# A change to a kernel

A Trainium2 kernel in raw Bass. Each change is traced through the code before it is run; then its result is given, and at the end why.

## The inputs

From the reference program:

~~~python
kernel_name = 'mk_decoder_preln_d1_seqx_r4_887ef1'
~~~

The reference program's inputs, by name, type and shape:

~~~text
x: float32 [8, 112, 512]
ctx_512: float32 [8, 375, 128]
L0_attn_Wq: float32 [512, 512]
L0_attn_Wk: float32 [128, 512]
L0_attn_Wv: float32 [128, 512]
L0_attn_Wp: float32 [512, 512]
L0_xattn_Wq: float32 [2048, 512]
L0_xattn_w_kc_q: float32 [16, 128, 384]
L0_xattn_w_kc_kv: float32 [16, 128, 128]
L0_xattn_W_qr: float32 [16, 384, 64]
L0_xattn_W_kr: float32 [16, 128, 64]
L0_xattn_Wo: float32 [512, 2048]
L0_ffn_gate: float32 [8, 512]
L0_ffn_expert_bias: float32 [8]
L0_ffn_w1: float32 [8, 256, 512]
L0_ffn_w2: float32 [8, 512, 256]
L0_ffn_w3: float32 [8, 256, 512]
L0_ffn_shared_w1: float32 [256, 512]
L0_ffn_shared_w2: float32 [512, 256]
L0_ffn_shared_w3: float32 [256, 512]
~~~

## The kernel

This version passes the check below. Parts that the changes do not touch are left out, as marked.

~~~python
from contextlib import ExitStack
from dataclasses import dataclass
import concourse.bass as bass
from concourse import mybir
F32 = mybir.dt.float32
F32R = mybir.dt.float32r
BF16 = mybir.dt.bfloat16
F16 = mybir.dt.float16
I32 = mybir.dt.int32
U32 = mybir.dt.uint32
ALU = mybir.AluOpType
ACT = mybir.ActivationFunctionType
X = mybir.AxisListType.X
B, T, C = 8, 112, 512
# ... lines 15 to 21 left out
L, LC = 375, 3
LP = L // LC
# ... lines 24 to 26 left out
HALF = B // 2
# ... lines 28 to 34 left out
ROW = C + 32
# ... lines 36 to 41 left out
def wait(eng, sem, value):
    if not (isinstance(value, int) and value <= 0):
        eng.wait_ge(sem, value)
# ... lines 45 to 48 left out
class Chain:
    def __init__(self, eng, sem):
        self.eng, self.sem, self.base, self.n = eng, sem, 0, 0
    def loop(self, base):
        self.base, self.n = base, 0
    def link(self, ins):
        self.n += 1
        ins.then_inc(self.sem, 1)
        self.eng.wait_ge(self.sem, self.base + self.n)
# ... lines 58 to 69 left out
def norm_scales(eng, own, norm, bs, steps=rsqrt_steps):
# ... lines 71 to 80 left out
def rsqrt(dve, link, var, y, t, y_i, var_i, steps=rsqrt_steps):
# ... lines 82 to 109 left out
def pick(dve, own, r, bias):
# ... lines 111 to 115 left out
    dve.wait_ge(own.sem, own.base + own.n)
# ... lines 117 to 119 left out
    dve.wait_ge(own.sem, own.base + own.n)
def mark(dve, own, r, iota, both_ready):
# ... lines 122 to 126 left out
    dve.wait_ge(own.sem, own.base + own.n)
# ... lines 128 to 159 left out
def build(nc, a, out):
    with ExitStack() as keep:
# ... lines 162 to 166 left out
        x_all = sb("x_all", [128, B, C])
        x_sb = x_all[0:T, :, :]
# ... lines 169 to 180 left out
        kept.update((name, sb(name, [T, EXPERTS])) for name in ("first", "limit", "jump"))
        kept.update(fxn_ready=sem("fxn_ready"), ends=sb("ends", [1, 2, EXPERTS]), shift=sb("shift_a", *ROUTE_SHAPES["weight"]))
# ... lines 183 to 187 left out
        kvn_dram = nc.dram_tensor("kvn_dram", (B, LP, LC, XD), F32).ap()
        kvt_dram = nc.dram_tensor("kvt_dram", (B, 128, 2, LE), F32).ap()
        aw_dram = nc.dram_tensor("aw_dram", (PAIRS, 128, C), F32).ap()
        slots_dram = nc.dram_tensor("slots_dram", (BLOCKS * 128, ROW), BF16).ap()
# ... lines 192 to 196 left out
        dve_chain = sem("dve_chain")
# ... lines 198 to 200 left out
        with ExitStack() as ctx:
            w13, w2, rows_a, spent = attention(nc, a, sem, sb, ctx, ident, x_all, x_sb, xn2_hl, w_raw, p_raw, mask, stats_all, ow_dram, kvn_dram, kvt_dram, aw_dram,
                      sw_raw, sw_hl, sd_raw, sd_hl, dve_chain, chain_end, slots_dram, done_dram, w13_dram, w2_dram, w_cast, rows_laid,
                      norm, small, kept, both_ready, rows_ready, s_ps, gu_done, norm0_ready, w_loaded)
        sb("shared_room", [128, 6 * KC * HID])
        experts(nc, a, sem, sb, ident, x_sb, xn2_hl, sw_hl, sd_hl, stats_all, dve_chain, chain_end, slots_dram, done_dram, w13_dram, w2_dram,
                w_cast, xg_late, norm, small, kept, both_ready, rows_ready, rows_a, s_ps, gu_done, norm0_ready, w_loaded, w13, w2, spent, out)
def attention(nc, a, sem, sb, ctx, ident, x_all, x_sb, xn2_hl, w_raw, p_raw, mask, stats_all, ow_dram, kvn_dram, kvt_dram, aw_dram,
              sw_raw, sw_hl, sd_raw, sd_hl, dve_chain, chain_end, slots_dram, done_dram, w13_dram, w2_dram, w_cast, rows_laid,
# ... lines 210 to 216 left out
    OT = 8 * T
    TILES = OT // 128
    ATILES = 4
    SLOTS = 9
    PSCALE = 2.0 ** 15
    PIECE = 128 - T
    OWN = T - (HALF - 1) * PIECE
# ... lines 224 to 227 left out
    def tile(name, shape, dt=F32):
        return sb(name, shape, dt, ctx)
# ... lines 230 to 240 left out
    with ExitStack() as room:
# ... lines 242 to 245 left out
        ctx_raw, kvn_sb = pairs("ctx_raw", [LP, LC, XD], F32, room), pairs("kvn_sb", [LP, LC, XD], F32, room)
        kcos, ksin, rot_t = (sb(name, [LP, LC, XD], F32, room) for name in ("kcos", "ksin", "rot_t"))
        kvn_sq, kvt_hl = sb("kvn_sq", [LP, 2, LC, XD], F32, room), sb("kvt_hl", [128, 2, LE], F32R, room)
# ... lines 249 to 260 left out
    qt_hl = tile("qt_hl", [128, 2, HALF, OT], F32R)
# ... lines 262 to 268 left out
    def context_tiles(s):
        kvr.append(tile(f"kvr{s}", [LP, LC * XD]))
        kvn.append(tile(f"kvn{s}", [LP, 2, LC * XD], F16))
# ... lines 272 to 285 left out
    ow.update((p, tile(f"ow{p}", [128, 2, 2, C], F16)) for p in (4, 5))
    with ExitStack() as room:
        sb("rows_gap", [128, ROWS_AT], BF16, room)
# ... lines 289 to 295 stand in the diff
    context_tiles(3)
    kvt.append(tile("kvt3", [128, 2, LE], F32R))
    xprob.update((z, tile(f"xprob{z}", [128, LE])) for z in range(7, SLOTS))
# ... lines 299 to 318 left out
    scale, rest, orest = tile("scale", [128, B + 1]), tile("rest", [128, B + 1]), tile("orest", [128, B])
    back, edge = tile("back", [128, B]), tile("edge", [128, 2])
    nmax, esum, erec = tile("nmax", [128, SLOTS]), tile("esum", [128, SLOTS]), tile("erec", [128, SLOTS])
    f_ps = [ctx.enter_context(nc.psum_tensor(f"f_ps{z}", [128, 512], F32)) for z in range(2)]
    b_ps = [ctx.enter_context(nc.psum_tensor(f"k_ps{z}", [128, 512], F32)) for z in range(2)]
    turn_ps = (f_ps[0][:, :], f_ps[1][:, :], s_ps[:, 3])
    c_ps, o_ps = b_ps
# ... lines 326 to 359 left out
    def cols(bank, rows=128):
        return bank[0:rows, 0:HT].rearrange("p (k t) -> p k t", k=KC)
# ... lines 362 to 370 left out
    xpv_done, xc_high, xc_low = sem("xpv_done"), sem("xc_high"), sem("xc_low")
    out_done, x_added = sem("xout_done"), sem("x_added")
# ... lines 373 to 404 left out
    def gives(m):
        return m % HALF == 0 and m < HALF * SHARED_TURNS
    def takes(m):
        return m % HALF > 0 and 0 <= m < HALF * SHARED_TURNS
# ... lines 409 to 414 stand in the diff
        return HALF * (n // (HALF * OCTS)) + n % HALF + 1
    def use(n, name):
        return sum(len(ring(m)) for m in range(n)) + ring(n).index(name)
# ... lines 418 to 421 left out
    def turned_cols(part):
        return slice(0, ATILES * 128) if part == "A" else slice(ATILES * 128, OT)
# ... lines 424 to 429 left out
    def batch(n):
        return HALF * (n // (HALF * OCTS)) + n % HALF
    with nc.Block() as block:
        @block.sync
        def _(sp):
# ... lines 435 to 460 left out
            def lent(half, z):
                b = HALF * half
                return x_all[OWN + z * PIECE:OWN + (z + 1) * PIECE, b, :], x_all[T:128, b + z + 1, :]
            def lend_tokens(half):
                for z in range(HALF - 1):
# ... lines 466 to 472 stand in the diff
            load_x(0)
            sp.dma_start(ident[:, :], a["ident"]).then_inc(const_loaded, 16)
# ... lines 475 to 536 left out
            for u in range(TURNS):
# ... lines 538 to 553 left out
                if u == 1:
                    sp.wait_ge(blank_ready, 2)
                    rows = slots_dram.rearrange("(j p) c -> p j c", p=128)
                    sp.dma_start(rows[:, :, 0:C], blank[:, :].bitcast(BF16).unsqueeze(1).broadcast_to([128, BLOCKS, C])).then_inc(rows_laid, 16)
                    sp.dma_start(rows[:, :, C:ROW].bitcast(I32), spare[:, :, :]).then_inc(rows_laid, 16)
# ... lines 559 to 580 left out
        def _(pe):
# ... lines 582 to 585 left out
            def scores_weight(p):
                pe.wait_ge(raw_m_loaded, 16 * p + 16)
                wait(pe, s_shifted, p)
# ... lines 589 to 612 left out
            def turn_context(b):
                pe.wait_ge(rot_done, b + 1)
                pe.wait_ge(b_copied, 2 * b + 1)
                for c in range(LC):
                    mm = pe.transpose(s_ps[:, 1, c * LP:(c + 1) * LP], kvn_sb[b % 2][:, c, :], ident[0:LP, 0:LP])
                mm.then_inc(kt_done, 1)
            def turn_x(i, q):
                pe.wait_ge(xn_ready, 2 * i + q + 1)
                wait(pe, qkt_copied, 4 * i)
# ... lines 622 to 667 left out
            def turn_probs(i, q):
                c = 2 * (i - 1) + q
                pe.wait_ge(p_ready, c + 1)
                if q == 0:
                    wait(pe, x2_low, c)
# ... lines 673 to 720 left out
            def x_take(n, name):
                wait(pe, emptied, use(n, name) - 2)
# ... lines 723 to 746 left out
            def x_scores(n, k):
# ... lines 748 to 753 left out
                wait(pe, xexp_done, g - 2)
                if (n, k) == (0, 1):
                    pe.wait_ge(scaled, 1)
                rows = slice(k * 128, (k + 1) * 128)
                mm3(pe, s_bank(n, k)[:, 0:LE], (qt_hl[:, 0, s, rows], qt_hl[:, 1, s, rows]),
# ... lines 759 to 767 left out
                    mm = pe.transpose(bank[0:LP, j * 128:(j + 1) * 128], xprob[slot(n - 1, k)][:, c * LP:(c + 1) * LP],
                                      ident[:, :])
                mm.then_inc(filled, 1)
# ... lines 771 to 777 stand in the diff
                    pe.wait_ge(kvn_low, kvn_count(n - 1))
                kv = kvn[(n - 1) % HALF]
                tok = slice(q * HT, (q + 1) * HT)
                for c in range(LC):
                    pe.wait_ge(emptied, use(n, f"{'AB'[q]}{c}") + 1)
                    mm = mm3(pe, c_ps[:, 0:HT], (kv[:, 0, c * XD:(c + 1) * XD], kv[:, 1, c * XD:(c + 1) * XD]),
                             (pt_hl[:, c, 0, tok], pt_hl[:, c, 1, tok]), start=(c == 0), stop=(c == LC - 1))
                mm.then_inc(xpv_done, 1)
            def x_project(m, i):
                if m < 0:
                    return
                q = i // 2
# ... lines 790 to 798 stand in the diff
                if gives(m):
                    mm = head_pair(p, q, i, m in (0, HALF))
                else:
                    for j in range(2):
# ... lines 803 to 805 left out
                        mm = mm3(pe, o_ps[0:rows, :], (ctx_hl[q][:, 0, h, 0:rows], ctx_hl[q][:, 1, h, 0:rows]),
                                 (ow[p][:, 0, j, :], ow[p][:, 1, j, :]), start=(i == 0 and j == 0), stop=(i == 3 and j == 1))
                mm.then_inc(out_done, 1)
            def head_pair(p, q, i, fresh):
                if p >= EARLY and fresh:
                    pe.wait_ge(ow_late, low_count(p, 1))
                for w, (x, y) in enumerate(((0, 0), (0, 1), (1, 0))):
                    for j in range(2):
                        mm = pe.matmul(o_ps[j * OWN:(j + 1) * OWN, :], ctx_hl[q][:, x, 2 * (i % 2) + j, 0:OWN], ow[p][:, y, j, :],
# ... lines 815 to 1014 left out
        def _(act):
            def x_high(i, q):
                act.wait_ge(xt_done, 2 * i + q + 1)
                act.copy(xt_hl[q][:, 0], cols(f_ps[q])).then_inc(xt_high, 1)
            def copy_v(i, q):
                b = 2 * i + q
                act.wait_ge(qkv_done, 2 * b + 2)
                wait(act, pv_done, b - 3)
                act.copy(v_sb[b % 4][:, :, :],
                         f_ps[1][0:T, 128:256].rearrange("p (g d) -> p g d", g=GROUPS)).then_inc(v_copied, 1)
            def copy_qk(i, q):
                for bank, dst in ((0, qt), (1, kt)):
                    act.wait_ge(qkt_done, 2 * (2 * i + q) + bank + 1)
                    wait(act, s_done, 2 * i + q)
                    act.copy(dst[:, :, :], cols(f_ps[bank])).then_inc(qkt_copied, 1)
            def exp(i, q):
                act.wait_ge(s_shifted, 2 * i + q + 1)
                act.activation(prob[q][:, :, :, :], prob[q][:, :, :, :], ACT.Exp, scale=SCALE).then_inc(s_exp, 1)
            def copy_probs(i, q):
                c = 2 * (i - 1) + q
                wait(act, pv_done, c)
                for j in range(PER):
                    act.wait_ge(pt_done, 4 * c + j + 1)
                    act.copy(probt[:, j],
                             b_ps[(j + q) % 2][0:T, 0:HT].rearrange("p (g t) -> p g t", g=GROUPS)).then_inc(pt_copied, 1)
            def heads_high(i, q):
                act.wait_ge(pv_done, 2 * (i - 1) + q + 1)
                act.copy(ot_hl[q][:, 0], cols(b_ps[q])).then_inc(ot_high, 1)
            def x2_part_high(i, q):
                c = 2 * (i - 1) + q
                act.wait_ge(x2t_done, c + 1)
                act.copy(x2_part(0, c), cols(b_ps[q])).then_inc(x2_high, 1)
            def copy_scores_weight(p):
                act.wait_ge(mt_done, p + 1)
                wait(act, tm_done, p)
                act.copy(mt_sb[:, :], s_ps[:, 0, 0:XK]).then_inc(mt_copied, 1)
            def copy_out_weight(p, i):
                if i == 0:
                    wait(act, b_stored, 16 * p)
                    wait(act, osq_done, p)
                act.wait_ge(b_done, 2 * p + i + 1)
                act.copy(bw_sb[:, i, :], s_ps[:, 1 + i, :]).then_inc(b_copied, 1)
            def copy_turned_scores_weight(p):
                act.wait_ge(tm_done, p + 1)
                act.copy(m_sb[:, :], s_ps[:, 0, 128:256]).then_inc(m_copied, 1)
            def copy_turned_query_weight(p):
                act.wait_ge(ta_done, p + 1)
                wait(act, a_stored, 16 * p)
                act.copy(aw_sb[:, :], s_ps[:, 0, :]).then_inc(a_ready, 1)
            def copy_query_weight(p):
                act.wait_ge(at_done, p + 1)
                wait(act, ta_done, p)
                act.copy(at_sb[:, :], s_ps[:, 3, :]).then_inc(at_copied, 1)
# ... lines 1068 to 1075 left out
            def context_turned_high(b):
                act.wait_ge(kt_done, b + 1)
                wait(act, kvt_stored, 16 * b)
                act.copy(kvt_hl[:, 0, 0:L], s_ps[:, 1, 0:L]).then_inc(kvt_high, 1)
            def high(n, name, dst, src):
                act.wait_ge(filled, use(n, name) + 1)
                act.copy(dst, src).then_inc(high_copied, 1)
# ... lines 1083 to 1095 left out
            def x_probs_high(n, part, c):
                if n:
                    name = f"{part}{c}"
                    act.wait_ge(filled, use(n, name) + 1)
                    act.activation(pt_hl[:, c, 0, turned_cols(part)], bank_of(n, name)[0:LP, 0:width(part)], ACT.Copy,
                                   scale=PSCALE).then_inc(high_copied, 1)
            def x_context_high(n, q):
                if n:
# ... lines 1104 to 1115 stand in the diff
                act.activation(xprob[z][:, 0:L], s_bank(n, k)[:, 0:L], ACT.Exp, bias=nmax[:, z:z + 1],
                               accum_out=esum[:, z:z + 1]).then_inc(xexp_done, 1)
            def x_query_weights_high(u, i):
                if u < TURNS:
                    act.wait_ge(qw_loaded[i], 32 * u + 32)
                    act.copy(qw[:, i, 0, :], qw_raw[:, i, 1, :]).then_inc(qw_high, 1)
# ... lines 1122 to 1124 left out
            def out_weights_high(p):
                if p < EARLY:
                    act.wait_ge(ow_scaled, p + 1)
                    act.copy(ow[p][:, 0], ow_raw[p % 2][:, :, :]).then_inc(ow_high, 1)
                else:
                    act.wait_ge(ow_loaded[p % 2], 16 * (p // 2) + 16)
                    act.activation(ow[p][:, 0], ow_raw[p % 2][:, :, :], ACT.Copy, scale=scale[:, B:B + 1]).then_inc(ow_high, 1)
            def context_split_high(n):
                half, s, m = n // (HALF * OCTS), n % HALF, batch(n)
# ... lines 1134 to 1139 left out
                act.activation(kvn[s][:, 0, :], kvr[s][:, :], ACT.Copy, scale=scale[0:LP, m:m + 1]).then_inc(kvn_high, 1)
            def shared_high(part):
                act.wait_ge(sw_loaded if part else sd_loaded, 16)
                act.copy(SHARED[part][1], SHARED[part][0]).then_inc(sh_high, 1)
            def tokens_high(b):
# ... lines 1145 to 1147 left out
                act.copy(xt0[:, :, :], cols(bank_of(n, name)))
                act.copy(x2_part(0, b), cols(bank_of(n, name))).then_inc(high_copied, 1)
            def second_high(b):
                name = f"X{b}"
                act.wait_ge(filled, use(AT[name], name) + 1)
                act.copy(x2_part(0, b), cols(bank_of(AT[name], name))).then_inc(high_copied, 1)
            def score_exp(b):
# ... lines 1155 to 1157 left out
                act.activation(bank[0:T, EXPERTS:2 * EXPERTS], bank[0:T, 0:EXPERTS], ACT.Exp, scale=-1.0).then_inc(high_copied, 1)
            def lay_first_rows():
                act.wait_ge(both_ready, 2)
                for b in range(HALF):
                    for r in range(IN_ATTENTION[b]):
                        act.activation(rows_a[:, b, r, 0:C], x_sb[:, b, :], ACT.Identity, bias=kept["shift"][:, r, b:b + 1],
                                       scale=kept["weight"][:, r, b:b + 1]).then_inc(rows_ready, 1)
# ... lines 1165 to 1204 left out
            def later_step(n):
# ... lines 1206 to 1212 left out
                x_probs_high(n, "B", 0)
                exps(n, 3)
                if s >= 2:
# ... lines 1216 to 1221 stand in the diff
                weights_high(HIGH_AFTER, n, "B1")
                exps(n, 5)
# ... lines 1224 to 1234 left out
            def last_step(n):
                for c in range(LC):
# ... lines 1237 to 1244 left out
            for k in range(KC):
                if k % 2 == 0:
                    act.wait_ge(wqkv_loaded[k // 2], 16)
                act.copy(wqkv_hl[:, 0, k, :], w_raw[:, k, :]).then_inc(wqkv_high, 1)
# ... lines 1249 to 1251 left out
            for i in range(ROUNDS):
# ... lines 1253 to 1301 left out
                if i == 0:
                    act.wait_ge(wp_loaded, 16)
                    act.copy(wp_hl[:, 0], p_raw[:, :, :]).then_inc(wp_high, 1)
# ... lines 1305 to 1336 left out
        def _(dve):
            own = Chain(dve, dve_chain)
            def layernorm(b0, dst, ready):
                dve.wait_ge(x1_added, b0 + 2)
                for q in range(2):
                    dve.bn_stats(stats[:, q, :], x_sb[:, b0 + q, :]).then_inc(dve_chain, 1)
                own.n += 2
                dve.wait_ge(dve_chain, own.base + own.n)
                for q in range(2):
                    dve.bn_aggr(var[:, q, :], stats[:, q, :]).then_inc(dve_chain, 1)
                own.n += 2
                dve.wait_ge(dve_chain, own.base + own.n)
                own.link(dve.tensor_copy(vv[:, :], var[:, :, 1]))
                rsqrt(dve, own.link, vv[:, :], rstd[:, :], newt[:, :], rstd[:, :].bitcast(I32), vv[:, :].bitcast(I32))
                wait(dve, x2t_done, b0)
                for q in range(2):
                    dve.tensor_scalar(dst[q][:, :], x_sb[:, b0 + q, :], var[:, q, 0:1], rstd[:, q:q + 1],
                                      ALU.subtract, ALU.mult).then_inc(ready, 1)
            def first_stats(b0, b1):
                for b in range(b0, b1):
                    if b % 2 == 0:
                        dve.wait_ge(x_loaded[b // 2], 16)
                    dve.bn_stats(stats_all[:, b, :], x_sb[:, b, :]).then_inc(dve_chain, 1)
                    own.n += 1
                dve.wait_ge(dve_chain, own.n)
                aggregate(dve, stats_all, first, slice(b0, b1), aggregated)
            def first_norm(i):
                wait(dve, xt_done, 2 * i)
                wait(dve, norm0_ready, min(i, 2))
                for q in range(2):
                    b = 2 * i + q
                    dve.tensor_scalar(xn[q][:, :], x_sb[:, b, :], mean1[:, b, 0:1], rstd1[:, b:b + 1],
                                      ALU.subtract, ALU.mult).then_inc(xn_ready, 1)
            def x_low(i, q):
                dve.wait_ge(xt_high, 2 * i + q + 1)
                dve.tensor_tensor(xt_hl[q][:, 1], cols(f_ps[q]), xt_hl[q][:, 0], ALU.subtract).then_inc(xt_low, 1)
            def rope(i, q):
                b = 2 * i + q
                for n, (h, t1, t2) in enumerate((
# ... lines 1376 to 1378 left out
                    if n == 0:
                        dve.wait_ge(qkv_done, 2 * b + 1)
                        wait(dve, qkt_done, 2 * (b - 1))
# ... lines 1382 to 1390 left out
            def shift(i, q):
# ... lines 1392 to 1395 left out
                wait(dve, pt_done, 4 * (b - 1))
                dve.tensor_tensor(prob[q][:, :, :, :], s4, top[:, :, :].unsqueeze(3).broadcast_to([T, PER, GROUPS, T]),
                                  ALU.subtract).then_inc(s_shifted, 1)
# ... lines 1399 to 1402 left out
            def heads_low(i, q):
                dve.wait_ge(ot_high, 2 * (i - 1) + q + 1)
                dve.tensor_tensor(ot_hl[q][:, 1], cols(b_ps[q]), ot_hl[q][:, 0], ALU.subtract).then_inc(ot_low, 1)
            def add(i, q):
                c = 2 * (i - 1) + q
                dve.wait_ge(pj_done, c + 1)
                dve.tensor_tensor(x_sb[:, c, :], x_sb[:, c, :], b_ps[q][0:T, :], ALU.add).then_inc(x1_added, 1)
            def x2_part_low(i, q):
                c = 2 * (i - 1) + q
                dve.wait_ge(x2_high, c + 1)
                dve.tensor_tensor(x2_part(1, c), cols(b_ps[q]), x2_part(0, c), ALU.subtract).then_inc(x2_low, 1)
            def copy_scores_weight(p):
                dve.wait_ge(tm_done, p + 1)
                wait(dve, at_done, p)
                dve.tensor_copy(m_sb[:, :], s_ps[:, 0, 128:256]).then_inc(m_copied, 1)
            def copy_query_weight(p):
                dve.wait_ge(ta_done, p + 1)
                wait(dve, a_stored, 16 * p)
                dve.tensor_copy(aw_sb[:, :], s_ps[:, 0, :]).then_inc(a_ready, 1)
            def context_turned_low(b):
                dve.wait_ge(kvt_high, b + 1)
                wait(dve, kvt_stored, 16 * b)
                dve.tensor_tensor(kvt_hl[:, 1, 0:L], s_ps[:, 1, 0:L], kvt_hl[:, 0, 0:L], ALU.subtract).then_inc(kvt_low, 1)
            def find_scales():
                dve.wait_ge(summed, 1)
                bank = s_ps[:, 1, 0:B + PAIRS]
                dve.tensor_copy(bound[:, 0:B], bank[:, 0:B]).then_inc(dve_chain, 1)
                dve.tensor_reduce(bound[:, B:B + 1], bank[:, B:B + PAIRS], X, ALU.max).then_inc(dve_chain, 1)
                own.n += 2
                dve.wait_ge(dve_chain, own.base + own.n)
                half = bound[:, :].bitcast(I32)
                own.link(dve.tensor_scalar(half, half, 24, None, ALU.logical_shift_right))
                dve.tensor_scalar(scale[:, :].bitcast(I32), half, float(-(1 << 23)), float(204 << 23), ALU.mult, ALU.add).then_inc(dve_chain, 1)
                dve.tensor_scalar(rest[:, :].bitcast(I32), half, float(1 << 23), float(50 << 23), ALU.mult, ALU.add).then_inc(dve_chain, 1)
                own.n += 2
                dve.wait_ge(dve_chain, own.base + own.n)
                dve.tensor_scalar(orest[:, :], rest[:, 0:B], rest[:, B:B + 1], None, ALU.mult).then_inc(scaled, 1)
            def context_split_low(n):
                s, m = n % HALF, batch(n)
# ... lines 1442 to 1444 left out
                dve.scalar_tensor_tensor(kvn[s][:, 1, :], kvr[s][:, :], scale[0:LP, m:m + 1], kvn[s][:, 0, :],
                                         ALU.mult, ALU.subtract).then_inc(kvn_low, 1)
            def low(n, name, dst, src, hi):
                dve.wait_ge(high_copied, use(n, name) + 1)
                dve.tensor_tensor(dst, src, hi, ALU.subtract).then_inc(emptied, 1)
# ... lines 1450 to 1457 left out
            def probs_low(n, part, c):
                if n:
                    name, tok = f"{part}{c}", turned_cols(part)
                    dve.wait_ge(high_copied, use(n, name) + 1)
                    dve.scalar_tensor_tensor(pt_hl[:, c, 1, tok], bank_of(n, name)[0:LP, 0:width(part)], PSCALE, pt_hl[:, c, 0, tok],
# ... lines 1463 to 1476 stand in the diff
                dve.tensor_reduce(nmax[:, z:z + 1], s_bank(n, k)[:, 0:L], X, ALU.max, negate=True).then_inc(xmax_done, 1)
            def recips(n, k):
# ... lines 1479 to 1481 left out
            def weights_low(n, place):
                for p, j in LOW_BEFORE.get((n, place), ()):
                    dve.wait_ge(ow_high, p + 1)
                    dve.scalar_tensor_tensor(ow[p][:, 1, j], ow_raw[p % 2][:, j, :], scale[:, B:B + 1], ow[p][:, 0, j],
                                             ALU.mult, ALU.subtract).then_inc(ow_late, 1)
            def x_add(m):
                if m < 0:
                    return
                dve.wait_ge(out_done, 4 * m + 4)
                b, add = batch(m), dve.scalar_tensor_tensor
                if m == 1:
# ... lines 1493 to 1506 stand in the diff
                first_of = orest.rearrange("p (h s) -> p h s", s=HALF)[:, :, 0:1]
                own.link(dve.scalar_tensor_tensor(by_half, first_of.broadcast_to([128, B // HALF, HALF]), edge[:, 1:2], by_half,
                                                  ALU.mult, ALU.add))
            def edges():
                dve.wait_ge(const_loaded, 16)
                dve.tensor_reduce(edge[:, 0:1], ident[:, 0:T], X, ALU.add).then_inc(dve_chain, 1)
                dve.tensor_reduce(edge[:, 1:2], ident[:, T:128], X, ALU.add).then_inc(dve_chain, 1)
                own.n += 2
# ... lines 1515 to 1521 stand in the diff
                name = f"T{b - 1}"
                if b:
# ... lines 1524 to 1527 left out
                dve.tensor_scalar(xn0[:, :], x_sb[:, b, :], norm[0][:, b, 0:1], norm[1][:, b:b + 1],
                                  ALU.subtract, ALU.mult).then_inc(xn0_ready, 1)
            def second_stats():
                for b in (B - 2, B - 1):
                    dve.bn_stats(stats_all[:, b, :], x_sb[:, b, :]).then_inc(dve_chain, 1)
                own.n += 2
                dve.wait_ge(dve_chain, own.base + own.n)
                aggregate(dve, stats_all, norm, slice(B - 2, B), aggregated)
            def second_normal(b):
# ... lines 1537 to 1540 left out
                dve.tensor_scalar(xn0[:, :], x_sb[:, b, :], norm[0][:, b, 0:1], norm[1][:, b:b + 1],
                                  ALU.subtract, ALU.mult).then_inc(xn0_ready, 1)
            def tokens_low(b, kind="T"):
                name = f"{kind}{b}"
                dve.wait_ge(high_copied, use(AT[name], name) + 1)
                dve.tensor_tensor(x2_part(1, b), cols(bank_of(AT[name], name)), x2_part(0, b), ALU.subtract).then_inc(emptied, 1)
# ... lines 1547 to 1553 left out
                dve.tensor_scalar(route.total[:, :], bank_of(AT["C"], "C")[0:T, n:n + EXPERTS], 127.0, None, ALU.add).then_inc(emptied, 1)
            def route_part(names):
                for name in names:
                    if name == "C":
                        round_counts()
                    elif name[0] in "TX":
                        tokens_low(int(name[1]), name[0])
# ... lines 1561 to 1568 stand in the diff
                    tokens_normal(0)
                if n == ROUTED + 5:
                    tokens_normal(2)
            def late_part(n):
                if n == 1:
                    second_stats()
                if n == 3:
# ... lines 1576 to 1581 stand in the diff
                    aggregate(dve, stats_all, norm, FIRST_HALF, aggregated)
                if n == ROUTED + 2:
                    dve.wait_ge(rows_laid, 16 * 6)
# ... lines 1585 to 1590 left out
            def start_step(n):
# ... lines 1592 to 1599 left out
                x_add(n - 2)
# ... lines 1601 to 1627 left out
            def later_step(n):
# ... lines 1629 to 1640 left out
                maxes(n, 4)
                recips(n, 3)
                early_part(n)
# ... lines 1644 to 1656 stand in the diff
                recips(n, 6)
                late_part(n)
                weights_low(n, "end")
                x_context_low(n, 1)
                route_part(BEHIND.get(n, ()))
            def last_step(n):
                for c in range(LC):
                    probs_low(n, "A", c)
                probs_low(n, "B", 0)
                x_add(n - 2)
# ... lines 1667 to 1670 left out
                dve.wait_ge(dve_chain, own.base + own.n)
# ... lines 1672 to 1685 left out
                x_add(n - 1)
                norm_stats(n - 1)
                dve.wait_ge(norm0_ready, 5)
                for b in range(HALF, B - 1):
                    dve.tensor_scalar(kept["fxn"][:, b - HALF, :], x_sb[:, b, :], norm[0][:, b, 0:1], norm[1][:, b:b + 1],
                                      ALU.subtract, ALU.mult).then_inc(kept["fxn_ready"], 1)
# ... lines 1692 to 1698 left out
            for k in range(KC):
                dve.wait_ge(wqkv_high, k + 1)
                dve.tensor_tensor(wqkv_hl[:, 1, k, :], w_raw[:, k, :], wqkv_hl[:, 0, k, :],
                                  ALU.subtract).then_inc(wqkv_low, 1)
# ... lines 1703 to 1760 left out
            x_heads_low(0, 1)
            heads_low(ROUNDS, 1)
# ... lines 1763 to 1768 stand in the diff
            maxes(0, 2)
            recips(0, 1)
            x_heads_low(0, 3)
# ... lines 1772 to 1785 left out
            dve.wait_ge(dve_chain, own.base + own.n)
            chain_end[0] = own.base + own.n
        @block.gpsimd
        def _(pool):
            own = Chain(pool, rot_chain)
            def rope_context(b):
# ... lines 1792 to 1794 left out
                wait(pool, kt_done, b - 1)
                wait(pool, rot_done, b)
                wait(pool, ksq_done, b - 1)
                wait(pool, kvn_stored[b % 2], 16 * (b // 2))
# ... lines 1799 to 1825 left out
            def query_weights_low(u, i):
                if u < TURNS:
                    pool.wait_ge(qw_high, qw_count(u, i))
                    pool.tensor_tensor(qw[:, i, 1, :], qw_raw[:, i, 1, :], qw[:, i, 0, :],
                                       ALU.subtract).then_inc(qw_low, 1)
            def scale_out_weights(p):
# ... lines 1832 to 1835 left out
                pool.tensor_tensor(raw, raw, scale[:, B:B + 1].broadcast_to([128, 2 * C]), ALU.mult).then_inc(ow_scaled, 1)
            def out_weights_low(p):
                pool.wait_ge(ow_high, p + 1)
                pool.tensor_tensor(ow[p][:, 1], ow_raw[p % 2][:, :, :], ow[p][:, 0], ALU.subtract).then_inc(ow_low, 1)
# ... lines 1840 to 1846 stand in the diff
                pool.wait_ge(sh_high, part + 1)
                raw, high, low = SHARED[part]
                pool.tensor_tensor(low, raw, high, ALU.subtract).then_inc(sh_low, 1)
            def lay_blank():
                pool.wait_ge(pj_done, B)
                pool.memset(blank[:, :], 0.0).then_inc(blank_ready, 1)
                pool.iota(spare[:, :, :], [[128, BLOCKS], [0, (ROW - C) // 2]], base=HALVES * SPARE, channel_multiplier=1).then_inc(blank_ready, 1)
                own.link(pool.iota(token[:, :, :, :], [[SPARE, HALVES], [1, TOP2], [TOP2 * T, HALF]], base=0, channel_multiplier=TOP2))
# ... lines 1855 to 1860 left out
            def first_half_ends():
# ... lines 1862 to 1868 left out
                own.link(pool.tensor_tensor(jump[:, :], jump[:, :], limit[:, :], ALU.subtract))
# ... lines 1870 to 1880 left out
            for i in range(ROUNDS):
# ... lines 1882 to 1894 left out
                if i == 0:
                    pool.wait_ge(wp_high, 1)
                    pool.tensor_tensor(wp_hl[:, 1], p_raw[:, :, :], wp_hl[:, 0], ALU.subtract).then_inc(wp_low, 1)
# ... lines 1898 to 1945 left out
def experts(nc, a, sem, sb, ident, x_sb, xt_hl, sw_hl, sd_hl, stats_all, dve_chain, chain_end, slots_dram, done_dram, w13_dram, w2_dram,
# ... lines 1947 to 1955 left out
    with ExitStack() as ctx:
        def tile(name, shape, dt=F32):
            return sb(name, shape, dt, ctx)
# ... lines 1959 to 1984 left out
        rows = tile("rows", [T, B, TOP2, ROW], BF16)
# ... lines 1986 to 1989 left out
        ps = [s_ps[:, z] for z in range(4)] + [ctx.enter_context(nc.psum_tensor(f"e_ps{z}", [128, 512], F32))[:, :] for z in range(4, 8)]
# ... lines 1991 to 1993 left out
        b_ps, h_ps, o_ps = ps[4:6], ps[6], ps[2:4]
# ... lines 1995 to 2012 left out
        def put_by(g):
            return [sum(1 for k in range(g) if k % SENT == z) for z in range(SENT)]
# ... lines 2015 to 2023 left out
        with nc.Block() as block:
            @block.sync
            def _(sp):
                def turn_slots(i):
                    z, j0, j1 = TURNS[i]
                    wait(sp, xg_loaded, 16 * i)
# ... lines 2030 to 2042 left out
                for stored, base in y_stored:
                    sp.wait_ge(stored, base + 16 * HALF)
            @block.gpsimd
            def _(pool):
# ... lines 2047 to 2054 left out
                late = rows[:, HALF:B, :, :].rearrange("t b r c -> t (b r) c").bitcast(I32)
# ... lines 2056 to 2060 left out
                for b in range(HALF, B):
                    for r in range(TOP2):
                        pool.wait_ge(slot_ready, 1 + TOP2 * (b - HALF) + r + 1)
                        send(b, r, rows[:, b, r, :])
                pool.wait_ge(hs_low, UNITS)
                every = hs[:, 1, :].bitcast(I32)
                pool.iota(every, [[1, N]], base=0, channel_multiplier=0).then_inc(tokens_laid, 1)
# ... lines 2068 to 2075 left out
            def _(pe):
# ... lines 2077 to 2114 left out
                def up(g, e):
# ... lines 2116 to 2121 left out
                    wait(pe, hid_done, g - 1)
# ... lines 2123 to 2125 left out
                def turn_hidden(g):
# ... lines 2127 to 2129 left out
                    wait(pe, hid_copied, g)
# ... lines 2131 to 2134 left out
                def down(g, e):
# ... lines 2136 to 2138 left out
                    wait(pe, o_copied, g - 1)
                    for m in range(HC):
                        mm = pe.matmul(o_ps[g % 2][:, :], hid_t[g % 2][:, m, :], w2[:, e, m, :], start=(m == 0), stop=(m == HC - 1))
# ... lines 2142 to 2162 left out
                def gather(b):
                    loaded, base = got_loaded[b]
                    pe.wait_ge(loaded, base + 16)
# ... lines 2166 to 2207 left out
            def _(act):
                def copy_tokens(s):
# ... lines 2210 to 2212 left out
                    act.copy(xt[:, :, s * T:(s + 1) * T], src).then_inc(t_copied, 1)
                    act.copy(xt_hl[:, 0, :, b * T:(b + 1) * T], src).then_inc(t_high, 1)
                def lay_row(b, r):
                    act.activation(rows_a[:, b, r, 0:C], x_sb[:, b, :], ACT.Identity, bias=kept["shift"][:, r, b:b + 1],
                                   scale=kept["weight"][:, r, b:b + 1]).then_inc(rows_ready, 1)
                def score_exp():
                    act.wait_ge(gate_done, 1)
                    act.activation(route.score[:, :, :], g_ps[0:T, 0:HALF * EXPERTS].rearrange("p (b e) -> p b e", b=HALF), ACT.Exp,
                                   scale=-1.0).then_inc(gate_exp, 1)
                def shared_silu(u):
                    act.wait_ge(gu_done, u + 1)
                    wait(act, h_done, u - 1)
                    act.activation(act_sb[u % 2][:, :], gu_ps[u][0][:, 0:HT], ACT.Silu).then_inc(silu_done, 1)
                def shared_high(u):
                    half, m = u // HC, u % HC
                    act.wait_ge(h_done, u + 1)
                    act.copy(hs_hl[:, 0, m, half * HT:(half + 1) * HT], hs[:, m, half * HT:(half + 1) * HT]).then_inc(hs_high, 1)
                def up_act(g):
                    act.wait_ge(up_done, g + 1)
                    wait(act, hid_done, g - 1)
                    act.activation(up_sb[g % 2][:, :], b_ps[g % 2][:, 0:HID], ACT.Silu).then_inc(up_silu, 1)
                def copy_hidden(g):
                    act.wait_ge(hid_turned, g + 1)
                    wait(act, o_done, g - 1)
                    act.copy(hid_t[g % 2][:, :, :],
# ... lines 2238 to 2257 left out
            def _(dve):
                own = Chain(dve, dve_chain)
                own.loop(chain_end[0])
                def normalise(b):
                    dve.tensor_scalar(xn[:, b - HALF, :], x_sb[:, b, :], mean[:, b, 0:1], rstd[:, b:b + 1],
                                      ALU.subtract, ALU.mult).then_inc(xn_ready, 1)
                def tokens_low(s):
# ... lines 2265 to 2267 left out
                    dve.tensor_tensor(xt_hl[:, 1, :, late], xt[:, :, tok], xt_hl[:, 0, :, late], ALU.subtract).then_inc(t_low, 1)
# ... lines 2269 to 2289 left out
                def owners():
                    n_f, start, last = route.n_f, route.start, ends[0:1, 0, EXPERTS - 1:EXPERTS]
                    own.link(dve.tensor_tensor(n_f[0:1, :], n_f[0:1, :], start[0:1, :], ALU.add))
                    own.link(dve.scalar_tensor_tensor(ends[:, 1, :], n_f[0:1, :], last, ends[:, 0, :], ALU.add, ALU.subtract))
# ... lines 2294 to 2306 left out
                def lay_rows(b):
                    s = b - HALF
                    for r in range(TOP2):
                        dve.tensor_scalar(rows[:, b, r, 0:C], xn[:, s, :], route.weight[:, r, s:s + 1], None,
# ... lines 2311 to 2316 left out
                def shared_hidden_low(u):
# ... lines 2318 to 2320 left out
                    dve.tensor_tensor(hs_hl[:, 1, m, tok], hs[:, m, tok], hs_hl[:, 0, m, tok], ALU.subtract).then_inc(hs_low, 1)
                def hidden(g):
                    dve.wait_ge(up_silu, g + 1)
                    wait(dve, hid_turned, g - 1)
                    dve.tensor_tensor(hid[g % 2][:, :], b_ps[g % 2][:, HID:2 * HID], up_sb[g % 2][:, :], ALU.mult).then_inc(hid_done, 1)
                def copy_out(g):
# ... lines 2327 to 2330 left out
                    dve.tensor_copy(o_sb[z][:, :], o_ps[g % 2][:, :]).then_inc(o_copied, 1)
# ... lines 2332 to 2346 left out
                aggregate(dve, stats_all, norm, last, dve_chain)
                own.n += 1
                dve.wait_ge(dve_chain, own.base + own.n)
# ... lines 2350 to 2385 left out
def kernel(**inputs):
# ... lines 2387 to 2391 left out
    def rows(w):
# ... lines 2393 to 2410 left out
    kcos = np.cos(xang).reshape(LC, LP, XD).transpose(1, 0, 2)
    ksin = (np.sin(xang) * sign).reshape(LC, LP, XD).transpose(1, 0, 2)
# ... lines 2413 to 2440 left out
~~~

## The check

Each version is built for the chip and then run in the instruction-level simulator with its race detector on. The run must end, and the outputs must be finite and agree with the reference within bounds. A version can fail by a data race, a semaphore race, a deadlock, NaN or inf, wrong values, a read of memory that it has not written, or a refusal by the build. The simulator fills memory that was never written with NaN and refuses most reads of bytes that still belong to an earlier tile. The race detector takes semaphore waits and drains, with what follows from them, as order. Queue order serves between TensorE's matmuls and transposes, except in the row-tile case below; on another engine it does not order a compute instruction's write after an earlier compute instruction's read, whatever the distance. It also counts as data races, when nothing orders them, two engines on one PSUM bank and 32-partition quadrant, reads included; two matmuls from different row tiles of one tiling mode into one bank and quadrant; and two Pool instructions in which different Q7 cores both read or both write the same 16 partitions, the cores being counted from each operand's start partition. A wait on an engine's compute instruction covers its earlier compute instructions. Most reads of SBUF or PSUM bytes last written under another tensor's name are refused, padding included.

## Change 1, to the kernel above

~~~diff
--- before.py
+++ after.py
@@ -289,7 +289,8 @@
         rows_a = sb("rows_a", [T, HALF, TOP2, ROW], BF16, room)
     ow.update((p, tile(f"ow{p}", [128, 2, 2, C], F16)) for p in (6, 7))
     pt_hl = tile("pt_hl", [LP, LC, 2, OT], F16)
-    tile("pt_rest", [128, LC * OT - 2 * 2 * C])
+    side = tile("side", [128, C])
+    tile("pt_rest", [128, LC * OT - 2 * 2 * C - C])
     ctx_hl = pairs("ctx_hl", [128, 2, 4, 128], F16)
     given = tile("given", [128, 2, 2, 4, T - OWN], F16)
     tile("ctx_rest", [128, 384])
@@ -409,6 +410,12 @@
     LAID = [mq for n in range(1, STEPS) for mq in ((n - 2, 1), (n - 1, 0)) if takes(mq[0])]
     def laid_count(m, q):
         return LAID.index((m, q)) + 1
+    def own_count(m, q):
+        return 2 * m + q + 1 + sum(2 for b in range(m) if gives(b)) + (q if gives(m) else 0)
+    def given_count(m, q):
+        return own_count(m, q) + 1
+    def added_count(m):
+        return m + 1 + sum(1 for b in range(m + 1) if gives(b))
     def given_of(x, q):
         return given[:, q, x]
     def kvn_count(n):
@@ -466,7 +473,7 @@
                     home, away = lent(half, z)
                     sp.dma_start(away, home).then_inc(x_moved, 16)
             def return_tokens(half, m):
-                sp.wait_ge(x_added, m + 1)
+                sp.wait_ge(x_added, added_count(m))
                 for z in range(HALF - 1):
                     home, away = lent(half, z)
                     sp.dma_start(home, away).then_inc(x_moved, 16)
@@ -771,7 +778,7 @@
             def gather(n, q):
                 if n == 0:
                     return
-                wait(pe, xc_low, 2 * (n - 1) + q)
+                wait(pe, xc_low, own_count(n - 1, q) - 1)
                 if n == 1 and q == 0:
                     pe.wait_ge(x1_added, B)
                 if q == 0:
@@ -790,9 +797,9 @@
                 p = pair_of(m, i)
                 if p < EARLY and m == 0:
                     pe.wait_ge(ow_low, p + 1)
-                pe.wait_ge(xc_low, 2 * m + q + 1)
-                if i == 0:
-                    wait(pe, x_added, m)
+                pe.wait_ge(xc_low, own_count(m, q))
+                if i == 0 and m:
+                    pe.wait_ge(x_added, added_count(m - 1))
                 if takes(m) and i % 2 == 0:
                     pe.wait_ge(pieces_laid, laid_count(m, q))
                 rows = 128 if takes(m) else T
@@ -1104,12 +1111,15 @@
                     act.wait_ge(xpv_done, 2 * (n - 1) + q + 1)
                     m, heads = n - 1, c_ps[:, 0:HT].rearrange("p (h t) -> p h t", h=4)
                     own_t = OWN if gives(m) else T
+                    act.activation(ctx_hl[q][:, 0, :, 0:own_t], heads[:, :, 0:own_t], ACT.Copy, scale=1.0 / PSCALE).then_inc(xc_high, 1)
                     if gives(m):
                         if m:
                             act.wait_ge(pieces_laid, laid_count(m - 1, q))
-                        act.activation(given_of(0, q), heads[:, :, OWN:T], ACT.Copy,
-                                       scale=1.0 / PSCALE)
-                    act.activation(ctx_hl[q][:, 0, :, 0:own_t], heads[:, :, 0:own_t], ACT.Copy, scale=1.0 / PSCALE).then_inc(xc_high, 1)
+                        act.activation(given_of(0, q), heads[:, :, OWN:T], ACT.Copy, scale=1.0 / PSCALE).then_inc(xc_high, 1)
+            def side_copy(m):
+                if m >= 0 and gives(m):
+                    act.wait_ge(out_done, 4 * m + 4)
+                    act.copy(side[0:OWN, :], o_ps[OWN:2 * OWN, :]).then_inc(x_added, 1)
             def exps(n, k):
                 z = slot(n, k)
                 act.wait_ge(xmax_done, TILES * n + k + 1)
@@ -1216,6 +1226,7 @@
                     x_query_weights_high(u + 1, 2 * (s - 2))
                 exps(n, 4)
                 x_context_high(n, 0)
+                side_copy(n - 2)
                 context_split_high(n)
                 route_part(INSIDE.get(n, ()))
                 x_probs_high(n, "B", 1)
@@ -1463,14 +1474,14 @@
                                              ALU.mult, ALU.subtract).then_inc(emptied, 1)
             def x_context_low(n, q):
                 if n:
-                    dve.wait_ge(xc_high, 2 * (n - 1) + q + 1)
+                    dve.wait_ge(xc_high, given_count(n - 1, q) if gives(n - 1) else own_count(n - 1, q))
                     m, heads = n - 1, c_ps[:, 0:HT].rearrange("p (h t) -> p h t", h=4)
                     own_t = OWN if gives(m) else T
-                    if gives(m):
-                        dve.scalar_tensor_tensor(given_of(1, q), heads[:, :, OWN:T],
-                                                 1.0 / PSCALE, given_of(0, q), ALU.mult, ALU.subtract)
                     dve.scalar_tensor_tensor(ctx_hl[q][:, 1, :, 0:own_t], heads[:, :, 0:own_t], 1.0 / PSCALE, ctx_hl[q][:, 0, :, 0:own_t],
                                              ALU.mult, ALU.subtract).then_inc(xc_low, 1)
+                    if gives(m):
+                        dve.scalar_tensor_tensor(given_of(1, q), heads[:, :, OWN:T], 1.0 / PSCALE, given_of(0, q),
+                                                 ALU.mult, ALU.subtract).then_inc(xc_low, 1)
             def maxes(n, k):
                 z = slot(n, k)
                 dve.wait_ge(xs_done, TILES * n + k + 1)
@@ -1493,14 +1504,18 @@
                     dve.wait_ge(x_moved, 16 * 2 * (HALF - 1))
                 if m == HALF * SHARED_TURNS:
                     dve.wait_ge(x_moved, 16 * 4 * (HALF - 1))
-                if gives(m):
-                    xb = x_all[0:OWN, b, :]
-                    own.link(add(xb, o_ps[0:OWN, :], back[0:OWN, b:b + 1], xb, ALU.mult, ALU.add))
-                    add(xb, o_ps[OWN:2 * OWN, :], back[0:OWN, b:b + 1], xb, ALU.mult, ALU.add).then_inc(x_added, 1)
-                else:
-                    rows = 128 if takes(m) else T
-                    xb = x_all[0:rows, b, :]
-                    add(xb, o_ps[0:rows, :], back[0:rows, b:b + 1], xb, ALU.mult, ALU.add).then_inc(x_added, 1)
+                if m % HALF == 0 and m:
+                    dve.wait_ge(dve_chain, own.base + own.n)
+                rows = OWN if gives(m) else 128 if takes(m) else T
+                xb = x_all[0:rows, b, :]
+                add(xb, o_ps[0:rows, :], back[0:rows, b:b + 1], xb, ALU.mult, ALU.add).then_inc(x_added, 1)
+            def side_add(m):
+                if m >= 0 and gives(m):
+                    b = batch(m)
+                    dve.wait_ge(x_added, added_count(m))
+                    dve.scalar_tensor_tensor(x_all[0:OWN, b, :], side[0:OWN, :], back[0:OWN, b:b + 1], x_all[0:OWN, b, :],
+                                             ALU.mult, ALU.add).then_inc(dve_chain, 1)
+                    own.n += 1
             def lent_scales():
                 own.link(dve.tensor_scalar(back[:, :], orest[:, :], edge[:, 0:1], None, ALU.mult))
                 by_half = back.rearrange("p (h s) -> p h s", s=HALF)
@@ -1515,7 +1530,7 @@
                 dve.wait_ge(dve_chain, own.base + own.n)
             def norm_stats(m):
                 if m >= 0 and m // HALF % OCTS == OCTS - 1 and not gives(m):
-                    dve.wait_ge(x_added, m + 1)
+                    dve.wait_ge(x_added, added_count(m))
                     dve.bn_stats(stats_all[:, batch(m), :], x_sb[:, batch(m), :]).then_inc(dve_chain, 1)
                     own.n += 1
             def tokens_normal(b):
@@ -1561,8 +1576,6 @@
                     else:
                         score_one(int(name[1]))
             def early_part(n):
-                if n == 1:
-                    lent_scales()
                 if n == 3:
                     second_normal(B - 2)
                 if n == ROUTED + 3:
@@ -1576,6 +1589,7 @@
                     second_normal(B - 1)
                 if n == ROUTED + 1:
                     dve.wait_ge(x_moved, 16 * 3 * (HALF - 1))
+                    dve.wait_ge(dve_chain, own.base + own.n)
                     dve.bn_stats(stats_all[:, 0, :], x_sb[:, 0, :]).then_inc(dve_chain, 1)
                     own.n += 1
                     dve.wait_ge(dve_chain, own.base + own.n)
@@ -1644,13 +1658,14 @@
                 weights_low(n, "context")
                 x_context_low(n, 0)
                 recips(n, 4)
+                x_add(n - 2)
                 context_split_low(n)
-                x_add(n - 2)
                 route_part(INSIDE.get(n, ()))
                 probs_low(n, "B", 1)
                 maxes(n, 5)
                 norm_stats(n - 2)
                 weights_low(n, "B2")
+                side_add(n - 2)
                 probs_low(n, "B", 2)
                 maxes(n, 6)
                 recips(n, 5)
@@ -1763,6 +1778,7 @@
             maxes(0, 0)
             recips(0, 0)
             pair_low(0, 3)
+            lent_scales()
             add(ROUNDS, 1)
             x_heads_low(0, 2)
             maxes(0, 1)
@@ -1840,7 +1856,7 @@
             def lay_pieces(m, q):
                 if takes(m):
                     z = m % HALF - 1
-                    pool.wait_ge(xc_low, 2 * (m - z - 1) + q + 1)
+                    pool.wait_ge(xc_low, given_count(m - z - 1, q))
                     pool.wait_ge(out_done, 4 * (m - 1) + 2 * q + 2)
                     pool.tensor_copy(ctx_hl[q][:, :, :, T:128], given[:, q, :, :, z * PIECE:(z + 1) * PIECE]).then_inc(pieces_laid, 1)
             def shared_low(part):
~~~

### Trace

**1. The hunks, in order.**
- Allocation: a new fp32 tile `side` [128, 512]; `pt_rest` shrinks by `C`.
- New helpers `own_count`, `given_count`, `added_count` renumber `xc_high`, `xc_low`, `x_added`.
- `return_tokens`: wait on `x_added` becomes `added_count(m)`.
- `gather` (PE): wait on `xc_low` becomes `own_count(n - 1, q) - 1`; guards `c_ps`.
- `x_project` (PE): waits `own_count(m, q)` on `xc_low`, `added_count(m - 1)` on `x_added`; touches `ctx_hl`, `o_ps`.
- `x_context_high` (ACT): the `ctx_hl` copy goes first, the `given` copy second, both increment `xc_high`. New `side_copy` reads `o_ps[OWN:2 * OWN]`, writes `side`, increments `x_added`.
- ACT `later_step` calls `side_copy(n - 2)`.
- `x_context_low` (DVE): same reordering, two increments of `xc_low` when `gives`.
- `x_add`: one add only, a new `dve_chain` wait; new `side_add` reads `side`, updates `x_all[0:OWN, b]`.
- `norm_stats`: wait renumbered.
- `lent_scales` leaves `early_part`, moves ahead of `add(ROUNDS, 1)`.
- `late_part`: a `dve_chain` wait before `bn_stats` of batch 0.
- DVE `later_step`: `x_add` moves before `context_split_low`; `side_add(n - 2)` added.
- `lay_pieces` (Pool): wait becomes `given_count`.

**2. Constants and space.** `PIECE` = 128 − 112 = 16, `HALF` = 4, `OWN` = 112 − 3·16 = 64, `OT` = 896. `pt_rest` was 3·896 − 2048 = 640 floats and is now 128; `side` takes 512, so the sum stays 2560 bytes per partition. Which other tiles overlap these bytes is in lines left out. `gives` holds for m = 0, 4, … below `HALF * SHARED_TURNS`.

**3. The counts on `xc_high` and `xc_low`.** With m = 0 and 4 giving, the increments run own(0,0) = 1, given(0,0) = 2, own(0,1) = 3, given(0,1) = 4, own(1,0) = 5, own(1,1) = 6, up to own(3,1) = 10, then own(4,0) = 11.
The formula gives `own_count(0,1)` = 0+1+1+0+1 = 3, `own_count(1,0)` = 2+0+1+2 = 5, `own_count(4,0)` = 8+1+2 = 11, `own_count(5,0)` = 10+1+4 = 15. All agree. Past the last giving turn the sum is constant and the count rises by two per m. Each semaphore has one incrementing engine.

**4. Is `c_ps` overwritten or shared too early?** `gather(1,1)` waits `xc_low` ≥ 2, the `given` subtraction of (0,0), which is the last DVE read of the bank. `gather(2,0)` waits ≥ 4, the last read of (0,1). DVE starts on `c_ps` only after `given_count` on `xc_high` for a giving m, that is after both ACT reads. ACT and DVE therefore never share the bank; the raised wait closes it.

**5. Is `o_ps` written while DVE still reads `c_ps`?** `x_project(0,0)` waits `xc_low` ≥ 1, so DVE may still be in the `given` subtraction. That reads `c_ps` = `b_ps[0]`, while PE writes `o_ps` = `b_ps[1]`, a separate PSUM tensor, and of `ctx_hl` reads only `ctx_hl[q][..., 0:OWN]`, complete at count 1. These accesses are disjoint.

**6. `given` and the Pool copy.** `lay_pieces(1,0)` has z = 0 and waits `given_count(0,0)` = 2, the low half of `given`; the high half precedes it through `xc_high`. The rewrite for m = 4 keeps `act.wait_ge(pieces_laid, laid_count(m - 1, q))`.
One wait has moved: the ACT write of `ctx_hl[q][:, 0, :, 0:64]` now stands ahead of it. Pool writes columns 112:128 of that tile, so the bytes differ. Against the PE read in `x_project(m - 1)` the remaining link is `xpv_done`, whose place in the PE program is left out.

**7. Do ACT and DVE collide on `o_ps`?** Both wait `out_done` ≥ 4m + 4 and nothing orders them with each other. `side_copy` reads partitions 64 to 127 (quadrants 2, 3); `x_add` reads `o_ps[0:64]` (quadrants 0, 1). The Trainium skill page "PSUM — Partial Sum Buffer" states that different quadrants of one bank run clean at the same time, and the check counts bank and quadrant. PSUM as a ScalarE source is legal, and the start partition 64 is a quadrant edge. No bank conflict arises here.

**8. `x_added` now has two incrementing engines.** For m = 0 the increments are `add(...).then_inc(x_added, 1)` on DVE and `act.copy(side...).then_inc(x_added, 1)` on ACT, in either order. `added_count(0)` = 2, `(1)` = 3, `(3)` = 5, `(4)` = 7, `(5)` = 8.
Can a wait be met by a wrong set of increments? The waits ask for 2 (`x_project(1,0)`, `side_add(0)`), 3, 4, 5, then 7. Values 1 and 6, where the order is open, are never waited for. The third increment comes from `x_add(1)`, which needs `out_done` ≥ 8, which needs `x_project(1,0)`, which waits for 2. So 2 is reached only by the two increments of m = 0. Likewise `side_copy(4)` needs `out_done` ≥ 20, behind `pe.wait_ge(x_added, 5)`. Every wait has one possible set.

**9. Can the new order lock up?** On ACT, `side_copy(m)` at step n = m + 2 waits `out_done` ≥ 4m + 4, the same value `x_add(m)` waits for, and follows `x_context_high(n, 0)` as `x_add` follows `x_context_low(n, 0)`. PE then needs the copy before `x_project(m + 1, 0)`. Moving `x_add` ahead of `context_split_low(n)` would stall only if `x_project(n - 2, 3)` came after a PE wait on that `kvn_low`; the PE order is left out. `side_copy` and `side_add` are called only in `later_step`; whether every giving m reaches it, n = 2 included, depends on the step dispatch, also left out.

**10. `side` and `x_all`.** `side_add(0)` waits `x_added` ≥ 2, which covers the write of `side[0:64]` and the first add into `x_all[0:64, b]`. Only written rows are read, and all SBUF operands start at partition 0.
Is `side` rewritten at m = 4 before `side_add(0)` has read it? `side_copy(4)` follows `out_done` ≥ 20, behind `x_added` ≥ 5, raised by `x_add(3)`, a later DVE instruction; the wait covers the earlier `side_add(0)`.
The next touch of the same batch rows is `x_add(8)`, preceded by the `dve_chain` wait under `m % HALF == 0 and m`, and `bn_stats` of batch 0 receives the same wait. `own.n += 1` matches the one increment. Values are unchanged: x + back·o₀ + back·o₁.

**11. `lent_scales` moved earlier.** It reads `orest`, last written by `find_scales` with `.then_inc(scaled, 1)`, and `edge`. In the new place it needs both to be complete. Its links wait on its own instructions only. Whether a wait on `scaled` or a later chain wait stands before it is in lines left out; `edges` ends on `dve.wait_ge(dve_chain, own.base + own.n)`.

**12. Forecast.** The counts agree, the two-engine semaphore has unambiguous waits, and no printed line yields a race or a cycle. The riskiest new access is the ACT read of `o_ps[64:128]` beside the DVE read of `o_ps[0:64]`, closed by the quadrant split and, toward the next PE write, by `pe.wait_ge(x_added, added_count(m - 1))`. The open points of steps 2, 6, 9 and 11 lie in unprinted lines. The version should pass.

Verdict before the run: it passes the check (chance of passing: 62 in 100).

### Result

The version passed the check. It also gave the right result on a Trainium2 chip.

## Why change 1 passed

A near version failed with a data race:

~~~text
PsumBankConflict: PSUM bank conflict (core 0): DVE READ(k_ps0) and the earlier Activation READ(k_ps0) both use PSUM bank 6, partitions 0-31, and nothing orders them: the earlier instruction is Activation instruction #195 and engine DVE is only synchronized with Activation instructions through #194.
Prior Instruction I-4341 : ACT Activation out=[dt.float16@given_set:[[768, 128], [1, 192]]] in=[dt.float32@k_ps0_set+64:[[512, 128], [112, 4], [1, 48]], 0, 0.000030517578125, 0] func=ActivationFunctionType.Copy  update:S[xc_high]++1
[cut]
~~~

From that version to this one:

~~~diff
--- before.py
+++ after.py
@@ -1475,5 +1475,5 @@
             def x_context_low(n, q):
                 if n:
-                    dve.wait_ge(xc_high, own_count(n - 1, q))
+                    dve.wait_ge(xc_high, given_count(n - 1, q) if gives(n - 1) else own_count(n - 1, q))
                     m, heads = n - 1, c_ps[:, 0:HT].rearrange("p (h t) -> p h t", h=4)
                     own_t = OWN if gives(m) else T
@@ -1481,5 +1481,4 @@
                                              ALU.mult, ALU.subtract).then_inc(xc_low, 1)
                     if gives(m):
-                        dve.wait_ge(xc_high, given_count(m, q))
                         dve.scalar_tensor_tensor(given_of(1, q), heads[:, :, OWN:T], 1.0 / PSCALE, given_of(0, q),
                                                  ALU.mult, ALU.subtract).then_inc(xc_low, 1)
~~~

The easiest place to break is `c_ps`, which is `b_ps[0]`, the tensor `k_ps0`. After the reordering, a giving turn has ScalarE read that bank twice: first the `ctx_hl` copy, then the `given` copy of columns `OWN:T` of each head, each incrementing `xc_high`. VectorE reads the same bank on all 128 partitions.

The check counts two engines on one bank and quadrant as a race, reads included, whatever the columns. The Trainium skill page "PSUM — Partial Sum Buffer" reports the same for trn2, with colliding readers mostly getting wrong data.

The line that holds is `dve.wait_ge(xc_high, given_count(n - 1, q) if gives(n - 1) else own_count(n - 1, q))`. For m = 0, q = 0 it asks for 2, so both ScalarE reads finish before the first VectorE read.

The near version waited `own_count` (1) there and put the `given_count` wait only before the second subtraction. The message names the earlier access: I-4341, writing `given` from `k_ps0` at offset 64 with 4 × 48 columns (`T - OWN` = 48). VectorE was synchronized through #194, one short of #195. The VectorE read is not printed; by the diff it is the `ctx_hl` subtraction, the one read of `heads` in `x_context_low` that stood ahead of the `given_count` wait.

In the kernel before the change, the `given` copy came first and the single increment sat on the later `ctx_hl` copy, which covered both reads.

The trace in hindsight. Step 4 decided it: VectorE starts on `c_ps` only after `given_count` on `xc_high`, past both ScalarE reads, the wait that the near version placed only before its second read. Step 10 is false in one point: `x_add(8)` is not the next add onto the rows of `side_add(0)`. `batch(4)` is 0 whenever `OCTS` is 2 or more, so `x_add(4)` comes first, and with `OCTS` = 1 `batch(8)` would lie beyond `B`. The `dve_chain` wait under `m % HALF == 0 and m` stands before `x_add(4)` as well, so the step's conclusion holds.

Steps 2, 6, 9 and 11 rested on left-out lines, and steps 3, 8 and 10 assumed `gives(4)` without a printed `SHARED_TURNS`. The pass settles these doubts for this build: no stale read through `side`, no flagged race between the earlier `ctx_hl` write and the PE read, no deadlock from the moved `x_add` or from `side_copy`, and no race or NaN from the earlier `lent_scales`. The order that protects each remains unprinted.

To carry over. When one engine's reads of a PSUM bank are reordered or given separate increments, check that another engine's first access to that bank and quadrant waits for the count of the last of those reads, even where the columns are disjoint and both sides only read.
